# A change to a kernel

A Trainium2 kernel in raw Bass. Each change is traced through the code before it is run; then its result is given, and at the end why.

## The inputs

The reference program's inputs, by name, type and shape:

~~~text
x: float32 [8, 512, 320]
ctx_2048: float32 [8, 1601, 512]
fside_Bx4x4_0: float32 [8, 4, 4]
L0_xattn_w_q: float32 [320, 320]
L0_xattn_w_k: float32 [512, 320]
L0_xattn_w_v: float32 [512, 320]
L0_xattn_w_k_ip: float32 [512, 320]
L0_xattn_w_v_ip: float32 [512, 320]
L0_xattn_w_out: float32 [320, 320]
L0_xattn_b_out: float32 [320]
~~~

## The kernel

This version passes the check below. Parts that the changes do not touch are left out, as marked.

~~~python
import numpy as np
import concourse.bass as bass
from concourse import mybir
from contextlib import ExitStack
FP32 = mybir.dt.float32
F32R = mybir.dt.float32r
ALU = mybir.AluOpType
ACT = mybir.ActivationFunctionType
AX = mybir.AxisListType
B, S, D, C = 8, 512, 320, 512
HEADS, DH = 20, 16
TOKENS = 1601
IPT = 8
TEXT = TOKENS - IPT
KEYS = 1600
GH = 4
NG = HEADS // GH
GR = GH * DH
CT = C // 128
QT = S // 128
FULL = KEYS // 128
TAIL = KEYS - FULL * 128
TAILV = TEXT - FULL * 128
KT = FULL + 1
HALF = KEYS // 2
CHUNK = HALF // 2
QHALF = S // 2
VW = DH + 1
PARTS = 2
STACK = 3 * DH
ROWS = STACK + PARTS
SIDES = 2
SIDE = 128 // SIDES
HEADS_IN_TURN = (2, 0, 3, 1)
RING = 3
# ... lines 36 to 42 stand in the diff
LEAD = 3
CHUNKS = FULL // 4
WIDE = 512
PAIRS = GH // SIDES * QT
NEGS = SIDES * PARTS * PAIRS
PROB_RING = 3
V_RING = 18
SCALE = float(DH) ** -0.5
NEG = -10000.0
GRID_W, GRID_H = 32, 16
V_EARLY = 9
PV_AT = {0: FULL, 2: 0, 3: 1, 4: 2, 6: 3, 7: 4, 8: 5, 10: 6, 11: 7, 12: 8, 14: 9, 15: 10, 16: 11}
# ... lines 55 to 58 left out
        at = 0
# ... lines 60 to 108 left out
def begins(turn):
    return turn is not None and turn[0] == 0
def ends(turn):
    return turn is not None and turn[1] == turn[2]
SPLITS = tuple((("Q", g + 2), ("K", g + 3, 0), ("K", g + 3, 1)) for g in range(NG))
SCALE_AT = (2, 2, 1, 1, 1)
INVERT_AT = 2
def work_order(first, last):
    plan, order = work_plan(first, last), {}
    for g in range(NG):
        for v in range(VISITS):
            if v == NEG_AT and not (last and g == NG - 1):
                order["NEG", g + 1] = len(order)
            piece, turn = plan.get((g, v), (None, None))
            if begins(turn):
                order[piece] = len(order)
# ... lines 125 to 135 stand in the diff
FIRST_WORK = len(work_order(True, False))
LOOP_WORK = len(work_order(False, False))
def tiles_at(v):
    return range(v * BANKS, min(EXPS, (v + 1) * BANKS))
def round_at(group_no, v):
# ... lines 141 to 143 left out
def v_slot(b, t):
    return (b * FULL + t) % V_RING if t < FULL else V_RING
def side_of(head):
    return head // 2, head % 2
def cross_attention(nc, x, x_t, ctx_t, ctx_ip_t, boxes, grid, own_k_rows, own_v_rows, ident, w_q, w_k, w_v, w_k_ip, w_v_ip,
                    w_out, b_out, out):
    scratch_k = nc.dram_tensor("scratch_k", (RING, PARTS, GR, KEYS), FP32, kind="Internal").ap()
    scratch_q = nc.dram_tensor("scratch_q", (RING, PARTS, GR, S), FP32, kind="Internal").ap()
    scratch_r = nc.dram_tensor("scratch_r", (GH, S), FP32, kind="Internal").ap()
    ctx = ExitStack()
    with ctx:
        def sb(name, shape, dt=FP32):
            return ctx.enter_context(nc.sbuf_tensor(name, shape, dt))
        def sem(name):
            return ctx.enter_context(nc.semaphore(name))
        wq = sb("wq", [128, 3, D])
        wk = sb("wk", [128, CT, D])
        wv = sb("wv", [128, CT, D])
        wout = sb("wout", [128, 4, D])
# ... lines 163 to 171 left out
        ctxt = sb("ctxt", [128, CT, KEYS])
        xt = sb("xt", [128, 3, S])
        xres = sb("xres", [128, QT, D])
        k_full = sb("k_full", [128, 2, CHUNK])
        k_parts = sb("k_parts", [128, PARTS, HALF])
        q_full = sb("q_full", [128, QHALF])
        q_parts = sb("q_parts", [128, PARTS, QHALF])
        k_stack = sb("k_stack", [128, RING, GH // SIDES, KEYS])
        k_tail = sb("k_tail", [128, RING, GH // SIDES, SIDES * TAIL])
# ... lines 181 to 194 left out
        kip = sb("kip", [128, NG, B * IPT])
        vip = sb("vip", [128, 3, B * IPT])
        kip_own = sb("kip_own", [128, NG, 8, IPT])
        vip_own = sb("vip_own", [128, 3, 8, IPT])
        s_ip = sb("s_ip", [128, QT, HEADS * IPT])
# ... lines 200 to 203 left out
        wk_ip = early[:, 0:CT * D].rearrange("p (c n) -> p c n", c=CT)
        wv_ip = early[:, CT * D:2 * CT * D].rearrange("p (c n) -> p c n", c=CT)
        ctx_ip = early[:, 2 * CT * D:2 * CT * D + CT * B * IPT].rearrange("p (c n) -> p c n", c=CT)
        exp_bank = ctx.enter_context(nc.psum_tensor("exp_bank", [128, BANKS, 512], FP32))
        max_bank = ctx.enter_context(nc.psum_tensor("max_bank", [128, BANKS, 512], FP32))
# ... lines 209 to 219 stand in the diff
        x_next_loaded = sem("x_next_loaded")
        residual_loaded = sem("residual_loaded")
# ... lines 222 to 227 stand in the diff
        k_stored = sem("k_stored")
# ... lines 229 to 234 stand in the diff
        max_scores = sem("max_scores")
        max_taken = sem("max_taken")
        max_third_taken = sem("max_third_taken")
        neg_step = sem("neg_step")
        neg_loaded = sem("neg_loaded")
# ... lines 240 to 251 left out
        work_full = sem("work_full")
        work_empty = sem("work_empty")
        out_stored = sem("out_stored")
        def work_number(b, piece, first, last):
            local = work_order(first, last)[piece]
            if first:
                return len(PRO) + local
# ... lines 259 to 264 stand in the diff
            for b in range(B):
                body(b, b == 0, b == B - 1)
        def exact(ap):
            return ap.bitcast(F32R)
        def loads_of(n):
            return (n // RING + 1) * LOADS * 16
        block = ctx.enter_context(nc.Block())
        @block.sync
        def _(sp):
            def store_k(n):
                sp.wait_ge(k_split, n * 2 + 2)
                for half in range(2):
                    sp.dma_start(scratch_k[n % RING, :, :, half * HALF:(half + 1) * HALF].rearrange("a r n -> r a n"),
                                 k_parts[half * GR:(half + 1) * GR, :, :]).then_inc(k_stored, 16)
            def store_q(n):
                sp.wait_ge(q_step, n * 2 + 2)
                for half in range(2):
                    sp.dma_start(scratch_q[n % RING, :, :, half * QHALF:(half + 1) * QHALF].rearrange("a r n -> r a n"),
                                 q_parts[half * GR:(half + 1) * GR, :, :]).then_inc(q_stored, 16)
# ... lines 284 to 302 stand in the diff
                for side in range(SIDES):
                    src = scratch_q[slot].rearrange("a (i s c) n -> s a i c n", s=SIDES, c=GH // SIDES)[side]
                    row = side * SIDE
                    for block, part in enumerate(Q_BLOCKS):
                        sp.dma_start(q_stack[row + block * DH:row + (block + 1) * DH, slot, :, :], src[part])\
                          .then_inc(stack_loaded[slot], 16)
            def load_x(b):
                sp.dma_start(xt[:, 0:2, :], x_t[b, 0:256, :].rearrange("(c p) n -> p c n", p=128)).then_inc(x_loaded, 16)
                sp.dma_start(xt[0:64, 2, :], x_t[b, 256:D, :]).then_inc(x_loaded, 16)
            def normalise(group_no):
                sp.wait_ge(o_read, group_no + 1)
                sp.dma_start(sums[:, :], o_sum[DH:128:32, :]).then_inc(sums_loaded, 16)
                sp.wait_ge(recips_ready, group_no + 1)
                sp.dma_start(scratch_r.rearrange("h (c n) -> (h c) n", n=GH * S // 128), recips[:, :])\
                  .then_inc(recips_stored, 16)
                sp.wait_ge(recips_stored, (group_no + 1) * 16)
                sp.dma_start(r_wide[:, :], scratch_r.unsqueeze(1).to_broadcast([GH, 32, S])).then_inc(r_wide_loaded, 16)
            def pack(group_no, g, out_done):
                sp.wait_ge(o_scaled, group_no + 1)
                if out_done is not None:
                    sp.wait_ge(work_full, out_done + 1)
                for h in range(GH):
                    row = (g % 2) * GR + h * DH
                    sp.dma_start(o_t[row:row + DH, g // 2, :], o_sum[h * 32:h * 32 + DH, :]).then_inc(o_packed, 16)
# ... lines 327 to 354 stand in the diff
                for g in range(NG):
                    group_no = b * NG + g
                    if g == 0 and not first:
                        if b > 1:
                            sp.wait_ge(out_stored, (b - 1) * QT * 16)
                        sp.dma_start(xres[:, :, :], x[b - 1].rearrange("(t p) d -> p t d", p=128))\
                          .then_inc(residual_loaded, 16)
                    if group_no:
                        normalise(group_no - 1)
                    if group_no + 2 < B * NG:
                        slot_free(group_no + 2)
# ... lines 366 to 371 stand in the diff
                        store_k(group_no + 3)
                    if g == 1:
                        pack(group_no - 1, 0, None if first else number(("OUT", QT - 1)))
                        if not first:
# ... lines 376 to 379 left out
            sp.dma_start(xres[:, :, :], x[B - 1].rearrange("(t p) d -> p t d", p=128)).then_inc(residual_loaded, 16)
            normalise(B * NG - 1)
            pack(B * NG - 1, NG - 1, None)
            for t in range(QT):
                store_out(B - 1, t, end + t)
            sp.wait_ge(out_stored, B * QT * 16)
        @block.tensor
# ... lines 387 to 419 stand in the diff
            def v_piece(t, ct_range):
                for ct in ct_range:
                    if t < FULL:
                        for at, rows in strips(128):
                            key = t * 128 + at
                            last = nc.tensor.matmul(work_bank[at:at + rows, 0:D], ctxt[:, ct, key:key + rows], wv[:, ct, :],
                                                    start=(ct == 0), stop=(ct == CT - 1))
                    else:
                        for odd in range(2):
                            for at, rows in strips(TAILV):
                                key = FULL * 128 + at
# ... lines 431 to 433 left out
                if ct_range[-1] == CT - 1:
                    last.then_inc(work_full, 1)
            def out_piece(t, k_range, bank=work_bank[:, 0:D], k_end=3):
# ... lines 437 to 441 left out
                if k_range[-1] == k_end:
                    last.then_inc(work_full, 1)
            def negative_piece(group_no):
                pe.wait_ge(neg_step, group_no * 3 + 3)
                nc.tensor.matmul(work_bank[0:NEGS, 0:128], neg_parts[:, :], ident_f[:, :], start=True, stop=True)\
                  .then_inc(work_full, 1)
            def work(b, piece, turn, first, last):
                number = lambda p: work_number(b, p, first, last)
                kind = piece[0]
                if begins(turn):
                    pe.wait_ge(work_empty, number(piece))
                if kind == "K":
                    k_piece(piece[1], piece[2], range(turn[0], turn[1]))
                elif kind == "Q":
                    if piece[1] == 5 and begins(turn):
                        pe.wait_ge(x_next_loaded, (b + 1) * 32)
                    q_piece(piece[1], range(turn[0], turn[1]))
                elif kind == "IP":
                    ip_piece(piece[1], number(("Q", piece[1])), b + (2 if piece[1] >= NG else 1))
                elif kind == "V":
                    if piece[1] == 0 and begins(turn):
                        pe.wait_ge(ctx_next_loaded, (b + 1) * CT * 16)
                    v_piece(piece[1], range(turn[0], turn[1]))
                elif kind == "OUT":
                    if piece[1] == 0 and begins(turn):
                        pe.wait_ge(o_packed, b * NG * 64)
# ... lines 468 to 473 stand in the diff
                                                   wout[:, 1, :], start=True, stop=True)
                    last_mm.then_inc(work_full, 1)
                elif kind == "WB":
                    for at, rows in strips(64):
                        nc.tensor.matmul(work_bank[at:at + rows, 0:D],
                                         vip_own[:, 0, :, :].rearrange("p h t -> p (h t)")[:, at:at + rows],
                                         wout[:, 0, :], start=True, stop=True)
                    nc.tensor.matmul(work_bank[64:96, 0:D], vip_own[0:64, 2, 0:GH, :].rearrange("p h t -> p (h t)"),
                                     wout[0:64, 2, :], start=True, stop=True).then_inc(work_full, 1)
                elif kind == "TA":
# ... lines 484 to 488 left out
                    last_mm.then_inc(work_full, 1)
                elif kind == "TB":
# ... lines 491 to 494 left out
                    last_mm.then_inc(work_full, 1)
            def begin_round(n, r):
                if r == 0:
                    pe.wait_ge(stack_loaded[n % RING], loads_of(n))
# ... lines 499 to 505 left out
            def max_tile(n, r, k):
                i, slot = (r - 1) * BANKS + k, n % RING
                side, at, chunk = i % SIDES, i // (SIDES * CHUNKS), i // SIDES % CHUNKS
# ... lines 509 to 513 left out
            def max_rest(n):
                slot = n % RING
# ... lines 516 to 524 left out
            def max_round(n, r):
# ... lines 526 to 528 left out
                else:
                    for k in range(BANKS - 1):
                        max_tile(n, r, k)
            def max_third(n, r):
                begin_third(n, r)
# ... lines 534 to 539 stand in the diff
                if at < FULL * GH:
                    kt, j = at // GH, at % GH
                    side, c = side_of(HEADS_IN_TURN[j])
                    stack = slice(side * SIDE, side * SIDE + ROWS)
                    nc.tensor.matmul(bank[:, :], exact(k_stack[stack, slot, c, kt * 128:(kt + 1) * 128]),
                                     exact(q_stack[stack, slot, c, :]), start=True, stop=True).then_inc(scores_ready, 1)
                else:
                    j = at - FULL * GH
                    nc.tensor.matmul(bank[:, :], exact(k_tail[0:SIDE + ROWS, slot, j, :]),
                                     exact(q_stack[0:SIDE + ROWS, slot, j, :]), start=True, stop=True).then_inc(scores_ready, 1)
            def pv_tile(group_no, kt):
                b, g = group_no // NG, group_no % NG
                pe.wait_ge(probs_ready, group_no * EXPS + min(EXPS, (kt + 1) * GH))
                if kt == 0:
                    pe.wait_ge(o_read, group_no)
                for h in range(GH):
                    head = g * GH + h
                    p = probs[:, kt % PROB_RING, h, :] if kt < FULL else probs_tail[:, side_of(h)[1], :]
                    last = nc.tensor.matmul(pv_bank[h * 32:h * 32 + VW, :],
# ... lines 559 to 604 stand in the diff
                    pe.wait_ge(consts_loaded, 80)
                    negative_piece(0)
                for _ in range(beside):
                    r = next(rounds)
                    max_round(r // ROUNDS, r % ROUNDS)
                    if r % ROUNDS:
                        max_third(r // ROUNDS, r % ROUNDS)
            def body(b, first, last):
                plan = work_plan(first, last)
                for g in range(NG):
                    group_no = b * NG + g
                    for v in range(VISITS):
# ... lines 617 to 628 left out
                        if v == NEG_AT and group_no + 1 < B * NG:
                            pe.wait_ge(work_empty, work_number(b, ("NEG", g + 1), first, last))
                            negative_piece(group_no + 1)
                        kt = PV_AT.get(v)
                        if kt is not None and (kt < FULL or group_no):
                            if g == 0 and V_EARLY <= kt < FULL:
                                pe.wait_ge(work_empty, work_number(b, ("V", kt), first, last) + 1)
                            if g == 1 and kt == FULL:
                                pe.wait_ge(work_empty, work_number(b, ("V", kt), first, last) + 1)
# ... lines 638 to 641 left out
            pv_tile(B * NG - 1, FULL)
# ... lines 643 to 645 left out
            pe.wait_ge(work_empty, len(PRO) + FIRST_WORK + (B - 2) * LOOP_WORK + len(work_order(False, True)))
            for t in range(QT):
                out_piece(t, (0, 1, 3), out_place(t), 2)
            pe.wait_ge(o_packed, B * NG * 64)
            for t in range(QT):
                out_piece(t, (2,), out_place(t), 2)
        @block.scalar
# ... lines 653 to 668 stand in the diff
                if before >= 0:
                    old_b, old_t = (before // FULL, before % FULL) if t < FULL else (b - 1, FULL)
                    act.wait_ge(pv_done, (old_b * NG + NG - 1) * KT + old_t + 1)
                v = v_ones[:, v_slot(b, t), :].rearrange("p (h d) -> p h d", d=VW)
                w = work_bank[:, 0:D].rearrange("p (h d) -> p h d", d=DH)
                if t < FULL:
                    copy(v[:, :, 0:DH], w[:, :, :]).then_inc(work_empty, 1)
                else:
                    v = v.rearrange("p (g s c) d -> p g s c d", s=SIDES, c=GH // SIDES)
                    w = w.rearrange("p (g s c) d -> p g s c d", s=SIDES, c=GH // SIDES)
                    for side in range(SIDES):
                        rows = slice(side * TAIL, side * TAIL + TAILV)
                        last = copy(v[rows, :, side, :, 0:DH], w[rows, :, side, :, :])
                    last.then_inc(work_empty, 1)
            def negative_copy(group_no, number, first_group):
                act.wait_ge(work_full, number + 1)
# ... lines 685 to 687 left out
                copy(neg_rows[:, :], work_bank[0:rows, 0:128]).then_inc(work_empty, 1)
                act.wait_ge(work_empty, number + 1)
                for side in range(SIDES):
                    first_row = side * SIDE + STACK
                    act.dma_start(q_stack[first_row:first_row + PARTS, group_no % RING, :, :],
                                  neg_rows[side * (rows // SIDES):(side + 1) * (rows // SIDES), :]).then_inc(neg_loaded, 16)
            def exp_tile(group_no, at):
                act.wait_ge(scores_ready, group_no * EXPS + at + 1)
                kt, j = at // GH, at % GH
                if j == 0:
                    if kt == FULL:
                        done = group_no * KT
                    elif kt >= PROB_RING:
                        done = group_no * KT + kt - PROB_RING + 1
                    else:
                        done = (group_no - 1) * KT + kt + FULL - PROB_RING + 1
                    if done > 0:
                        act.wait_ge(pv_done, done)
                dst = probs[:, kt % PROB_RING, HEADS_IN_TURN[j], :] if kt < FULL else probs_tail[:, j, :]
                nc.scalar.activation(dst, exp_bank[:, at % BANKS, :], ACT.Exp, scale=SCALE).then_inc(probs_ready, 1)
            def o_copy(group_no):
# ... lines 709 to 729 stand in the diff
            def body(b, first, last):
                plan = work_plan(first, last)
                for g in range(NG):
                    group_no = b * NG + g
                    for v in range(VISITS):
# ... lines 735 to 738 left out
                        if v == NEG_AT and group_no + 1 < B * NG:
                            negative_copy(group_no + 1, work_number(b, ("NEG", g + 1), first, last), False)
                        if (g, v) == (2, 8):
                            act.wait_ge(ip_step, b * 5 + 3)
                            nc.scalar.activation(s_ip[:, :, :], s_ip[:, :, :], ACT.Exp).then_inc(ip_exp, 1)
                        piece, turn = plan.get((g, v), (None, None))
# ... lines 745 to 753 left out
                        elif kind == "WA":
                            act.wait_ge(work_full, number + 1)
                            copy(wout[64:128, 3, :], work_bank[64:128, 0:D]).then_inc(work_empty, 1)
                        elif kind == "WB":
                            act.wait_ge(work_full, number + 1)
                            copy(wout[0:64, 3, :], work_bank[0:64, 0:D])
                            copy(wout[64:96, 2, :], work_bank[64:96, 0:D]).then_inc(work_empty, 1)
                        elif kind == "TA":
                            act.wait_ge(work_full, number + 1)
                            copy(o_t[:, 3, :], work_bank[:, :]).then_inc(work_empty, 1)
                        elif kind == "TB":
                            act.wait_ge(work_full, number + 1)
                            copy(o_t[64:96, 2, :], work_bank[64:96, :]).then_inc(work_empty, 1)
# ... lines 767 to 769 left out
        def _(dve):
            def ip_scale(g, number):
                dve.wait_ge(work_full, number + 1)
                src = work_bank[:, 0:128].rearrange("p (n f m) -> p n f m", n=2, f=2)
                for half in range(2):
                    last = nc.vector.tensor_scalar(
                        s_ip[:, half * 2:half * 2 + 2, (g % NG) * 32:(g % NG + 1) * 32], src[:, :, half, :], SCALE, None, ALU.mult)
                last.then_inc(work_empty, 1)
            def take_max(n, r):
                count = n * EXPS + SIDES + r * BANKS
                if r == 0:
                    dve.wait_ge(max_scores, count)
                    nc.vector.reduce_max(tile_max[:, :, CHUNKS, :].rearrange("p q s -> p s q"),
                                         max_bank[:, 0:SIDES, :].rearrange("p s (q k) -> p s q k", k=TAIL), AX.X).then_inc(max_taken, 1)
                    return
                i, place = (r - 1) * BANKS, round_place(n, r)
# ... lines 786 to 788 left out
                nc.vector.reduce_max(flat[:, at:at + 2], place[:, 0:2, :], AX.X).then_inc(max_taken, 1)
                dve.wait_ge(max_scores, count)
                nc.vector.reduce_max(flat[:, at + 2:at + 3], place[:, 2, :], AX.X).then_inc(max_third_taken, 1)
# ... lines 792 to 806 left out
            def ip_softmax_1(b, number):
                scores = s_ip[:, :, :].rearrange("p q (h t) -> p q h t", t=IPT)
                m = mask[:, b, :, :]
                dve.wait_ge(work_empty, number + 1)
# ... lines 811 to 827 left out
            def out_add(b, t, number, src):
                dve.wait_ge(work_full, number + 1)
                if t == 0:
                    dve.wait_ge(residual_loaded, b * 16)
                nc.vector.tensor_tensor(xres[:, t, :], src, xres[:, t, :], ALU.add)\
                  .then_inc(work_empty, 1)
            nc.vector.memset(zero[:, :], 0.0).then_inc(cleared, 1)
            nc.vector.memset(wq[64:128, 2, :], 0.0).then_inc(cleared, 1)
            nc.vector.memset(xt[64:128, 2, :], 0.0).then_inc(cleared, 1)
            nc.vector.memset(q_stack[:, :, :, :], 0.0).then_inc(stack_cleared, 1)
            nc.vector.memset(k_tail[:, :, :, :], 0.0).then_inc(mask_step, 1)
            dve.wait_ge(mask_step, 1)
            for side in range(SIDES):
                rows = slice(side * SIDE + SIDE // 2, (side + 1) * SIDE)
                nc.vector.memset(k_tail[rows, :, :, side * TAIL:(side + 1) * TAIL], 1.0).then_inc(stack_cleared, 1)
            nc.vector.memset(k_stack[SIDE // 2:SIDE, :, :, :], 1.0).then_inc(stack_cleared, 1)
            nc.vector.memset(pv_bank[:, :], 0.0).then_inc(cleared, 1)
# ... lines 845 to 847 left out
            nc.vector.memset(v_ones[:, 0:V_RING, DH:HEADS * VW:VW], 1.0).then_inc(cleared, 1)
            for side in range(SIDES):
                nc.vector.memset(v[side * TAIL:side * TAIL + TAILV, :, side, :, DH], 1.0).then_inc(cleared, 1)
            nc.vector.memset(o_t[96:97, 2, :], 1.0).then_inc(cleared, 1)
            nc.vector.memset(neg_parts[:, :], 0.0).then_inc(cleared, 1)
            dve.wait_ge(consts_loaded, 80)
            tests = ((0, 0, ALU.is_ge), (1, 1, ALU.is_ge), (0, 2, ALU.is_le), (1, 3, ALU.is_le))
            step = 2
            for n, (axis, corner, op) in enumerate(tests):
                place = grid_sb[:, axis, :].unsqueeze(1).unsqueeze(3).to_broadcast([128, B, QT, 4])
                limit = box[:, :, :, corner].unsqueeze(2).to_broadcast([128, B, QT, 4])
                nc.vector.tensor_tensor((cmp if n else inside)[:, :, :, :], place, limit, op).then_inc(mask_step, 1)
# ... lines 860 to 866 left out
            nc.vector.tensor_scalar(mask[:, :, :, IPT // 2:IPT], inside[:, :, :, :], -NEG, NEG, ALU.mult, ALU.add)\
              .then_inc(mask_step, 1)
            nc.vector.reduce_max(outside[:, :, :], inside[:, :, :, :], AX.X).then_inc(mask_step, 1)
            dve.wait_ge(mask_step, step + 2)
            nc.vector.tensor_scalar(mask[:, :, :, 0:IPT // 2], outside[:, :, :].unsqueeze(3).to_broadcast([128, B, QT, 4]),
                                    NEG, None, ALU.mult).then_inc(mask_step, 1)
# ... lines 873 to 880 stand in the diff
                    if r == ROUNDS - 1:
                        negative_parts(0)
            def body(b, first, last):
                plan = work_plan(first, last)
                for g in range(NG):
                    group_no = b * NG + g
                    for v in range(VISITS):
# ... lines 888 to 896 left out
                        piece, turn = plan.get((g, v), (None, None))
# ... lines 898 to 911 left out
        def _(pool):
            def split_k(n, c, number):
                pool.wait_ge(work_empty, number + 1)
                if c == 0:
                    pool.wait_ge(k_stored, n * 32)
                part = k_parts[:, :, c * CHUNK:(c + 1) * CHUNK]
                nc.gpsimd.tensor_tensor(exact(part[:, 0, :]), k_full[:, c, :], zero[:, :].to_broadcast([128, CHUNK]), ALU.add)\
                  .then_inc(k_high, 1)
                pool.wait_ge(k_high, n * 2 + c + 1)
                nc.gpsimd.tensor_tensor(exact(part[:, 1, :]), k_full[:, c, :], part[:, 0, :], ALU.subtract).then_inc(k_split, 1)
            def split_q(n, number):
                pool.wait_ge(work_empty, number + 1)
                pool.wait_ge(q_stored, n * 32)
                nc.gpsimd.tensor_tensor(exact(q_parts[:, 0, :]), q_full[:, :], zero[:, :].to_broadcast([128, QHALF]), ALU.add)\
                  .then_inc(q_step, 1)
                pool.wait_ge(q_step, n * 2 + 1)
                nc.gpsimd.tensor_tensor(exact(q_parts[:, 1, :]), q_full[:, :], q_parts[:, 0, :], ALU.subtract).then_inc(q_step, 1)
            def own_k(b):
                src = kip[:, :, b * IPT:(b + 1) * IPT].unsqueeze(2).to_broadcast([128, NG, 8, IPT])
# ... lines 931 to 933 left out
            def own_v(b):
                src = vip[:, :, b * IPT:(b + 1) * IPT]
                nc.gpsimd.tensor_tensor(vip_own[:, 0:2, :, :], src[:, 0:2, :].unsqueeze(2).to_broadcast([128, 2, 8, IPT]),
                                        own_v_sb[:, :].unsqueeze(1).unsqueeze(3).to_broadcast([128, 2, 8, IPT]), ALU.mult)
                nc.gpsimd.tensor_tensor(vip_own[0:64, 2, 0:GH, :], src[0:64, 2, :].unsqueeze(1).to_broadcast([64, GH, IPT]),
                                        own_v_sb[0:64, 0:GH].unsqueeze(2).to_broadcast([64, GH, IPT]), ALU.mult).then_inc(vip_ready, 1)
# ... lines 940 to 942 left out
            def load_ctx(b):
                n = (b - 1) * NG + NG // 2 + 1
                pool.wait_ge(stack_loaded[n % RING], loads_of(n))
                for c in range(CT):
                    pool.dma_start(ctxt[:, c, :], ctx_t[b, c * 128:(c + 1) * 128, :]).then_inc(ctx_next_loaded, 16)
            def load_x(b):
                pool.dma_start(xt[:, 0:2, :], x_t[b, 0:256, :].rearrange("(c p) n -> p c n", p=128)).then_inc(x_next_loaded, 16)
                pool.dma_start(xt[0:64, 2, :], x_t[b, 256:D, :]).then_inc(x_next_loaded, 16)
            pool.dma_start(own_k_sb[:, :], own_k_rows).then_inc(consts_loaded, 16)
            pool.dma_start(own_v_sb[:, :], own_v_rows).then_inc(consts_loaded, 16)
            pool.dma_start(ident_f[:, :], ident).then_inc(consts_loaded, 16)
# ... lines 954 to 970 stand in the diff
                number = lambda piece: work_number(b, piece, first, last)
                for g in range(NG):
                    splits = [p for p in SPLITS[g] if not (last and p[1] > 4)]
                    for n, piece in enumerate(splits):
                        if n == SCALE_AT[g] and (g or not first):
                            scale_o(b * NG + g - 1)
                        if piece[0] == "K":
                            split_k(b * NG + piece[1], piece[2], number(piece))
                        else:
                            split_q(b * NG + piece[1], number(piece))
                            if piece == ("Q", 4) and not last:
# ... lines 982 to 988 left out
                    if g == 2 and not last:
                        pool.wait_ge(work_full, number(("IP", 4)) + 1)
# ... lines 991 to 1003 left out
    rows = np.arange(128)[:, None]
# ... lines 1005 to 1031 left out
~~~

## The check

Each version is built for the chip and then run in the instruction-level simulator with its race detector on. The run must end, and the outputs must be finite and agree with the reference within bounds. A version can fail by a data race, a semaphore race, a deadlock, NaN or inf, wrong values, a read of memory that it has not written, or a refusal by the build. The simulator fills memory that was never written with NaN and refuses most reads of bytes that still belong to an earlier tile. The race detector takes semaphore waits and drains, with what follows from them, as order. Queue order serves between TensorE's matmuls and transposes, except in the row-tile case below; on another engine it does not order a compute instruction's write after an earlier compute instruction's read, whatever the distance. It also counts as data races, when nothing orders them, two engines on one PSUM bank and 32-partition quadrant, reads included; two matmuls from different row tiles of one tiling mode into one bank and quadrant; and two Pool instructions in which different Q7 cores both read or both write the same 16 partitions, the cores being counted from each operand's start partition. A wait on an engine's compute instruction covers its earlier compute instructions. Most reads of SBUF or PSUM bytes last written under another tensor's name are refused, padding included.

## Change 1, to the kernel above

~~~diff
--- before.py
+++ after.py
@@ -36,7 +36,8 @@
 EXPS = FULL * GH + GH // 2
 BLOCKS = (0, 0, 1)
 Q_BLOCKS = (0, 1, 0)
-LOADS = SIDES * (2 * len(BLOCKS) + len(Q_BLOCKS))
+LOADS = SIDES * (len(BLOCKS) + len(Q_BLOCKS))
+TAIL_LOADS = SIDES * len(BLOCKS)
 BANKS = 3
 VISITS = FULL * GH // BANKS + 1
 ROUNDS = VISITS
@@ -125,11 +126,11 @@
     return order
 ALL = (0, 4, 4)
 HALVES = ((0, 2, 4), (2, 4, 4))
-PRO_PLAN = [(p, ALL, 0) for p in (("K", 0, 0), ("K", 0, 1))]
-PRO_PLAN += [(("Q", 0), (0, 3, 3), 0), (("KIP",), ALL, 0), (("IP", 0), ALL, 0), (("K", 1, 0), ALL, 0), (("K", 1, 1), ALL, 0)]
-PRO_PLAN += [(("Q", 1), (0, 3, 3), 0), (("IP", 1), ALL, 0), (("VIP",), ALL, 0)]
+PRO_PLAN = [(p, ALL, 0) for p in (("K", 0, 0), ("K", 0, 1))] + [(("Q", 0), (0, 3, 3), 0)]
+PRO_PLAN += [(p, ALL, 0) for p in (("K", 1, 0), ("K", 1, 1), ("KIP",), ("VIP",), ("IP", 0))] + [(("Q", 1), (0, 3, 3), 0), (("IP", 1), ALL, 0)]
+TWO_PLACES = len(PRO_PLAN)
 PRO_PLAN += [(p, half, 1) for p in [("V", t) for t in range(4)] + [("K", 2, 0), ("K", 2, 1), ("V", 4), ("V", 5)] for half in HALVES]
-PRO_PLAN += [(("V", 6), ALL, 1), (("NEG", 0), ALL, 0), (("V", 7), ALL, 2), (("V", 8), ALL, 1)]
+PRO_PLAN += [(("V", 6), ALL, 1), (("V", 7), ALL, 0), (("NEG", 0), ALL, 0), (("V", 8), HALVES[0], 1), (("V", 8), HALVES[1], 2)]
 assert sum(n for _, _, n in PRO_PLAN) == ROUNDS + LEAD
 PRO = [piece for piece, turn, _ in PRO_PLAN if begins(turn)]
 PRO_ORDER = {p: n for n, p in enumerate(PRO)}
@@ -209,11 +210,11 @@
         pv_bank = ctx.enter_context(nc.psum_tensor("pv_bank", [128, 512], FP32))
         work_bank = ctx.enter_context(nc.psum_tensor("work_bank", [128, 512], FP32))
         weights_ip_loaded = sem("weights_ip_loaded")
-        wk_loaded = sem("wk_loaded")
+        start_loaded = [sem(f"start_loaded{ct}") for ct in range(CT)]
         wq_loaded = sem("wq_loaded")
-        weights_loaded = sem("weights_loaded")
+        wv_loaded = sem("wv_loaded")
+        wout_loaded = sem("wout_loaded")
         consts_loaded = sem("consts_loaded")
-        ctx_first_loaded = sem("ctx_first_loaded")
         ctx_loaded = sem("ctx_loaded")
         x_loaded = sem("x_loaded")
         ctx_next_loaded = sem("ctx_next_loaded")
@@ -222,6 +223,7 @@
         cleared = sem("cleared")
         mask_step = sem("mask_step")
         stack_cleared = sem("stack_cleared")
+        stack_end_cleared = sem("stack_end_cleared")
         k_copied = sem("k_copied")
         k_high = sem("k_high")
         k_split = sem("k_split")
@@ -229,6 +231,7 @@
         q_step = sem("q_step")
         q_stored = sem("q_stored")
         stack_loaded = [sem(f"stack_loaded{slot}") for slot in range(RING)]
+        tail_loaded = [sem(f"tail_loaded{slot}") for slot in range(RING)]
         scores_ready = sem("scores_ready")
         probs_ready = sem("probs_ready")
         pv_done = sem("pv_done")
@@ -259,6 +262,8 @@
             return b * LOOP_WORK + (len(PRO) + FIRST_WORK - LOOP_WORK + local)
         def round_place(n, r):
             return exp_bank if n == 0 and r % 2 else max_bank
+        def piece_place(number):
+            return exp_bank[:, BANKS - 1, :] if number < TWO_PLACES and number % 2 else work_bank[:, :]
         def out_place(t):
             return max_bank[:, t, 0:D] if t < BANKS else work_bank[:, 0:D]
         def batches(body):
@@ -284,19 +289,22 @@
             def slot_free(n):
                 if n >= RING:
                     sp.wait_ge(scores_ready, (n - RING + 1) * EXPS)
+            def k_side(n, side):
+                return scratch_k[n % RING].rearrange("a (i s c) n -> s a i c n", s=SIDES, c=GH // SIDES)[side]
             def load_k(n):
                 sp.wait_ge(k_stored, (n + 1) * 32)
                 slot = n % RING
                 for side in range(SIDES):
-                    src = scratch_k[slot].rearrange("a (i s c) n -> s a i c n", s=SIDES, c=GH // SIDES)[side]
-                    row = side * SIDE
-                    tail = slice(side * TAIL, (side + 1) * TAIL)
                     for block, part in enumerate(BLOCKS):
-                        sp.dma_start(k_stack[row + block * DH:row + (block + 1) * DH, slot, :, :], src[part])\
-                          .then_inc(stack_loaded[slot], 16)
+                        row = side * SIDE + block * DH
+                        sp.dma_start(k_stack[row:row + DH, slot, :, :], k_side(n, side)[part]).then_inc(stack_loaded[slot], 16)
+            def load_tail(n):
+                slot = n % RING
+                for side in range(SIDES):
                     for block, part in enumerate(BLOCKS):
-                        sp.dma_start(k_tail[row + block * DH:row + (block + 1) * DH, slot, :, tail],
-                                     src[part][:, :, FULL * 128:KEYS]).then_inc(stack_loaded[slot], 16)
+                        row = side * SIDE + block * DH
+                        sp.dma_start(k_tail[row:row + DH, slot, :, side * TAIL:(side + 1) * TAIL],
+                                     k_side(n, side)[part][:, :, FULL * 128:KEYS]).then_inc(tail_loaded[slot], 16)
             def load_q(n):
                 sp.wait_ge(q_stored, (n + 1) * 32)
                 slot = n % RING
@@ -327,28 +335,25 @@
             def store_out(b, t, number):
                 sp.wait_ge(work_empty, number + 1)
                 sp.dma_start(out[b, t * 128:(t + 1) * 128, :], xres[:, t, :]).then_inc(out_stored, 16)
-            sp.dma_start(wk[:, :, :], w_k.rearrange("(c p) n -> p c n", p=128)).then_inc(wk_loaded, 16)
+            chunk = lambda a, c: a.rearrange("p (f c n) -> p f c n", f=2, c=2)[:, :, c, :]
             for c in range(2):
                 for ct in range(CT):
-                    chunk = lambda a: a.rearrange("p (f c n) -> p f c n", f=2, c=2)[:, :, c, :]
-                    sp.dma_start(chunk(ctxt[:, ct, :]), chunk(ctx_t[0, ct * 128:(ct + 1) * 128, :]))\
-                      .then_inc(ctx_loaded if c else ctx_first_loaded, 16)
+                    sp.dma_start(chunk(ctxt[:, ct, :], c), chunk(ctx_t[0, ct * 128:(ct + 1) * 128, :], c))\
+                      .then_inc(ctx_loaded if c else start_loaded[ct], 16)
             sp.dma_start(wq[:, 0:2, :], w_q[0:256, :].rearrange("(c p) n -> p c n", p=128)).then_inc(wq_loaded, 16)
             sp.dma_start(wq[0:64, 2, :], w_q[256:D, :]).then_inc(wq_loaded, 16)
             load_x(0)
-            sp.dma_start(ctx_ip, ctx_ip_t.rearrange("(c p) n -> p c n", p=128)).then_inc(weights_ip_loaded, 16)
-            sp.dma_start(wk_ip, w_k_ip.rearrange("(c p) n -> p c n", p=128)).then_inc(weights_ip_loaded, 16)
-            sp.dma_start(wv_ip, w_v_ip.rearrange("(c p) n -> p c n", p=128)).then_inc(weights_ip_loaded, 16)
-            sp.dma_start(wv[:, :, :], w_v.rearrange("(c p) n -> p c n", p=128)).then_inc(weights_loaded, 16)
-            sp.dma_start(wout[:, 0:2, :], w_out[0:256, :].rearrange("(c p) n -> p c n", p=128)).then_inc(weights_loaded, 16)
-            sp.dma_start(wout[0:64, 2, :], w_out[256:D, :]).then_inc(weights_loaded, 16)
-            sp.dma_start(wout[96:97, 2, :], b_out.unsqueeze(0)).then_inc(weights_loaded, 16)
-            sp.wait_ge(stack_cleared, 5)
             for n in range(2):
                 store_k(n)
+                store_q(n)
+                sp.wait_ge(stack_cleared, 4)
+                sp.wait_ge(stack_end_cleared, 1)
                 load_k(n)
-                store_q(n)
                 load_q(n)
+                load_tail(n)
+            sp.dma_start(wout[:, 0:2, :], w_out[0:256, :].rearrange("(c p) n -> p c n", p=128)).then_inc(wout_loaded, 16)
+            sp.dma_start(wout[0:64, 2, :], w_out[256:D, :]).then_inc(wout_loaded, 16)
+            sp.dma_start(wout[96:97, 2, :], b_out.unsqueeze(0)).then_inc(wout_loaded, 16)
             store_k(2)
             def body(b, first, last):
                 number = lambda piece: work_number(b, piece, first, last)
@@ -366,6 +371,7 @@
                         load_k(group_no + 2)
                         store_q(group_no + 2)
                         load_q(group_no + 2)
+                        load_tail(group_no + 2)
                     if group_no and g != 1:
                         pack(group_no - 1, (g - 1) % NG, None)
                     if group_no + 3 < B * NG:
@@ -387,33 +393,35 @@
         def _(pe):
             def strips(rows):
                 return [(at, min(32, rows - at)) for at in range(0, rows, 32)]
-            def k_piece(g, c, ct_range):
+            def k_piece(g, c, ct_range, place=work_bank):
                 for ct in ct_range:
+                    if g == 0 and c == 0:
+                        pe.wait_ge(start_loaded[ct], 32)
                     for half in range(2):
                         keys = half * HALF + c * CHUNK
                         for at, rows in strips(GR):
                             dims = (g % NG) * GR + at
-                            last = nc.tensor.matmul(work_bank[half * GR + at:half * GR + at + rows, 0:CHUNK],
+                            last = nc.tensor.matmul(place[half * GR + at:half * GR + at + rows, 0:CHUNK],
                                                     wk[:, ct, dims:dims + rows], ctxt[:, ct, keys:keys + CHUNK],
                                                     start=(ct == 0), stop=(ct == CT - 1))
                 if ct_range[-1] == CT - 1:
                     last.then_inc(work_full, 1)
-            def q_piece(g, ct_range):
+            def q_piece(g, ct_range, place=work_bank):
                 for ct in ct_range:
                     for half in range(2):
                         for at, rows in strips(GR):
                             dims = (g % NG) * GR + at
-                            last = nc.tensor.matmul(work_bank[half * GR + at:half * GR + at + rows, 0:QHALF],
+                            last = nc.tensor.matmul(place[half * GR + at:half * GR + at + rows, 0:QHALF],
                                                     wq[:, ct, dims:dims + rows], xt[:, ct, half * QHALF:(half + 1) * QHALF],
                                                     start=(ct == 0), stop=(ct == 2))
                 if ct_range[-1] == 2:
                     last.then_inc(work_full, 1)
-            def ip_piece(g, q_number, kip_count):
+            def ip_piece(g, q_number, kip_count, place=work_bank):
                 pe.wait_ge(work_empty, q_number + 1)
                 pe.wait_ge(kip_ready, kip_count)
                 for n in range(2):
                     for at, rows in strips(128):
-                        last = nc.tensor.matmul(work_bank[at:at + rows, n * 64:(n + 1) * 64],
+                        last = nc.tensor.matmul(place[at:at + rows, n * 64:(n + 1) * 64],
                                                 q_full[:, n * 128 + at:n * 128 + at + rows],
                                                 kip_own[:, g % NG, :, :].rearrange("p h t -> p (h t)"), start=True, stop=True)
                 last.then_inc(work_full, 1)
@@ -468,6 +476,7 @@
                     out_piece(piece[1], range(turn[0], turn[1]))
                 elif kind == "WA":
                     pe.wait_ge(vip_ready, b + 1)
+                    pe.wait_ge(wout_loaded, 48)
                     for at, rows in strips(64):
                         last_mm = nc.tensor.matmul(work_bank[64 + at:64 + at + rows, 0:D],
                                                    vip_own[:, 1, :, :].rearrange("p h t -> p (h t)")[:, at:at + rows],
@@ -534,6 +543,8 @@
                 max_tile(n, r, BANKS - 1)
             def exp_tile(n, at):
                 slot, bank = n % RING, exp_bank[:, at % BANKS, :]
+                if at == FULL * GH:
+                    pe.wait_ge(tail_loaded[slot], (n // RING + 1) * TAIL_LOADS * 16)
                 before = n * EXPS + at - (BANKS if at >= 2 else 2)
                 if before >= 0:
                     pe.wait_ge(probs_ready, before + 1)
@@ -559,46 +570,46 @@
                                             v_ones[:, v_slot(b, kt), head * VW:(head + 1) * VW], p,
                                             start=(kt == 0), stop=(kt == FULL))
                 last.then_inc(pv_done, 1)
-            def ip_keys():
+            def ip_keys(place):
                 for g in range(NG):
                     for half in range(2):
                         for ct in range(CT):
-                            last = nc.tensor.matmul(work_bank[half * GR:(half + 1) * GR, g * 64:(g + 1) * 64],
+                            last = nc.tensor.matmul(place[half * GR:(half + 1) * GR, g * 64:(g + 1) * 64],
                                                     wk_ip[:, ct, g * GR:(g + 1) * GR], ctx_ip[:, ct, :],
                                                     start=(ct == 0), stop=(ct == CT - 1))
                 last.then_inc(work_full, 1)
-            def ip_values():
+            def ip_values(place):
                 for m, rows in enumerate((128, 128, 64)):
                     for ct in range(CT):
-                        last = nc.tensor.matmul(work_bank[0:rows, m * 64:(m + 1) * 64],
+                        last = nc.tensor.matmul(place[0:rows, m * 64:(m + 1) * 64],
                                                 wv_ip[:, ct, m * 128:m * 128 + rows], ctx_ip[:, ct, :],
                                                 start=(ct == 0), stop=(ct == CT - 1))
                 last.then_inc(work_full, 1)
             rounds = iter(range(ROUNDS + LEAD))
-            pe.wait_ge(wk_loaded, 16)
-            pe.wait_ge(ctx_first_loaded, CT * 16)
             for piece, turn, beside in PRO_PLAN:
                 number = PRO_ORDER[piece]
-                if number and begins(turn):
-                    pe.wait_ge(work_empty, number)
+                place = piece_place(number)
+                before = number - 1 if number < TWO_PLACES else number
+                if before > 0 and begins(turn):
+                    pe.wait_ge(work_empty, before)
                 if piece[0] == "K":
                     if piece == ("K", 0, 1):
                         pe.wait_ge(ctx_loaded, CT * 16)
-                    k_piece(piece[1], piece[2], range(turn[0], turn[1]))
+                    k_piece(piece[1], piece[2], range(turn[0], turn[1]), place)
                 elif piece[0] == "Q":
                     pe.wait_ge(wq_loaded, 32)
                     pe.wait_ge(x_loaded, 32)
                     pe.wait_ge(cleared, 3)
-                    q_piece(piece[1], range(turn[0], turn[1]))
+                    q_piece(piece[1], range(turn[0], turn[1]), place)
                 elif piece[0] == "KIP":
                     pe.wait_ge(weights_ip_loaded, 48)
-                    ip_keys()
+                    ip_keys(place)
                 elif piece[0] == "IP":
-                    ip_piece(piece[1], PRO_ORDER["Q", piece[1]], 1)
+                    ip_piece(piece[1], PRO_ORDER["Q", piece[1]], 1, place)
                 elif piece[0] == "VIP":
-                    ip_values()
+                    ip_values(place)
                 elif piece[0] == "V":
-                    pe.wait_ge(weights_loaded, 64)
+                    pe.wait_ge(wv_loaded, 16)
                     v_piece(piece[1], range(turn[0], turn[1]))
                 else:
                     pe.wait_ge(cleared, 9)
@@ -653,16 +664,16 @@
         def _(act):
             def copy(dst, src):
                 return nc.scalar.activation(dst, src, ACT.Copy)
-            def k_copy(n, c, number):
+            def k_copy(n, c, number, place=work_bank):
                 act.wait_ge(work_full, number + 1)
                 if n:
                     act.wait_ge(k_split, (n - 1) * 2 + c + 1)
-                copy(k_full[:, c, :], work_bank[:, 0:CHUNK]).then_inc(work_empty, 1)
-            def q_copy(n, number):
+                copy(k_full[:, c, :], place[:, 0:CHUNK]).then_inc(work_empty, 1)
+            def q_copy(n, number, place=work_bank):
                 act.wait_ge(work_full, number + 1)
                 if n:
                     act.wait_ge(q_step, n * 2)
-                copy(q_full[:, :], work_bank[:, 0:QHALF]).then_inc(work_empty, 1)
+                copy(q_full[:, :], place[:, 0:QHALF]).then_inc(work_empty, 1)
             def v_copy(b, t, number):
                 act.wait_ge(work_full, number + 1)
                 before = b * FULL + t - V_RING if t < FULL else (b - 1) * FULL + FULL - 1
@@ -709,21 +720,34 @@
                 act.wait_ge(pv_done, (group_no + 1) * KT)
                 act.wait_ge(o_packed, group_no * 64)
                 copy(o_sum[:, :], pv_bank[:, :]).then_inc(o_read, 1)
+            for ct in range(CT):
+                act.dma_start(wk[:, ct, :], w_k[ct * 128:(ct + 1) * 128, :]).then_inc(start_loaded[ct], 16)
             for piece in PRO:
                 number = PRO_ORDER[piece]
+                place = piece_place(number)
                 if piece[0] == "K":
-                    k_copy(piece[1], piece[2], number)
+                    k_copy(piece[1], piece[2], number, place)
                 elif piece[0] == "Q":
-                    q_copy(piece[1], number)
+                    q_copy(piece[1], number, place)
+                    if piece[1] == 0:
+                        act.dma_start(wv[:, :, :], w_v.rearrange("(c p) n -> p c n", p=128)).then_inc(wv_loaded, 16)
                 elif piece[0] == "KIP":
                     act.wait_ge(work_full, number + 1)
-                    copy(kip[:, :, :].rearrange("p g n -> p (g n)"), work_bank[:, 0:D]).then_inc(work_empty, 1)
+                    copy(kip[:, :, :].rearrange("p g n -> p (g n)"), place[:, 0:D]).then_inc(work_empty, 1)
                 elif piece[0] == "VIP":
                     act.wait_ge(work_full, number + 1)
-                    copy(vip[:, 0:2, :].rearrange("p m n -> p (m n)"), work_bank[:, 0:128])
-                    copy(vip[0:64, 2, :], work_bank[0:64, 128:192]).then_inc(work_empty, 1)
-                    act.wait_ge(cleared, 9)
+                    copy(vip[:, 0:2, :].rearrange("p m n -> p (m n)"), place[:, 0:128])
+                    copy(vip[0:64, 2, :], place[0:64, 128:192]).then_inc(work_empty, 1)
+                elif piece[0] == "IP":
+                    act.wait_ge(work_full, number + 1)
+                    src = place[:, 0:128].rearrange("p (n f m) -> p n f m", n=2, f=2)
+                    for half in range(2):
+                        last = nc.scalar.activation(s_ip[:, half * 2:half * 2 + 2, piece[1] * 32:(piece[1] + 1) * 32], src[:, :, half, :],
+                                                    ACT.Copy, scale=SCALE)
+                    last.then_inc(work_empty, 1)
                 elif piece[0] == "V":
+                    if piece[1] == 0:
+                        act.wait_ge(cleared, 9)
                     v_copy(0, piece[1], number)
                 elif piece[0] == "NEG":
                     negative_copy(0, number, True)
@@ -873,8 +897,6 @@
             dve.wait_ge(mask_step, step + 3)
             rounds = iter(range(ROUNDS + LEAD))
             for piece, turn, beside in PRO_PLAN:
-                if piece[0] == "IP":
-                    ip_scale(piece[1], PRO_ORDER[piece])
                 for _ in range(beside):
                     r = next(rounds)
                     take_max(r // ROUNDS, r % ROUNDS)
@@ -954,17 +976,24 @@
             pool.dma_start(grid_sb[:, :, :], grid).then_inc(consts_loaded, 16)
             pool.dma_start(box[:, :, :, :].rearrange("p b m k -> p (b m k)"),
                            boxes.rearrange("b m k -> (b m k)").partition_broadcast(128)).then_inc(consts_loaded, 16)
-            nc.gpsimd.memset(k_stack[SIDE + SIDE // 2:128, :, :, :], 1.0).then_inc(stack_cleared, 1)
-            pool.wait_ge(consts_loaded, 80)
-            pool.wait_ge(stack_cleared, 5)
+            nc.gpsimd.memset(k_stack[SIDE + SIDE // 2:128, :, :, :], 1.0).then_inc(stack_end_cleared, 1)
+            pool.dma_start(ctx_ip, ctx_ip_t.rearrange("(c p) n -> p c n", p=128)).then_inc(weights_ip_loaded, 16)
+            pool.dma_start(wk_ip, w_k_ip.rearrange("(c p) n -> p c n", p=128)).then_inc(weights_ip_loaded, 16)
+            pool.dma_start(wv_ip, w_v_ip.rearrange("(c p) n -> p c n", p=128)).then_inc(weights_ip_loaded, 16)
+            pool.wait_ge(stack_end_cleared, 1)
             pool.wait_ge(cleared, 1)
             for g in range(2):
-                if g == 1:
+                if g == 0:
+                    for c in range(2):
+                        split_k(0, c, PRO_ORDER["K", 0, c])
+                    split_q(0, PRO_ORDER["Q", 0])
+                    for c in range(2):
+                        split_k(1, c, PRO_ORDER["K", 1, c])
+                else:
+                    pool.wait_ge(consts_loaded, 80)
                     pool.wait_ge(work_empty, PRO_ORDER["KIP",] + 1)
                     own_k(0)
-                for c in range(2):
-                    split_k(g, c, PRO_ORDER["K", g, c])
-                split_q(g, PRO_ORDER["Q", g])
+                    split_q(1, PRO_ORDER["Q", 1])
             for c in range(2):
                 split_k(2, c, PRO_ORDER["K", 2, c])
             def body(b, first, last):
~~~

### Trace

1. Hunks in order.
- `LOADS` drops from 18 to 2*(3+3) = 12 and `TAIL_LOADS` = 6 is new.
- `PRO_PLAN` is reordered, with `TWO_PLACES` = 10.
- `weights_loaded`, `wk_loaded` and `ctx_first_loaded` become `start_loaded[4]`, `wv_loaded` and `wout_loaded`. New semaphores are `stack_end_cleared` and `tail_loaded[3]`.
- `piece_place` puts odd pieces below 10 in `exp_bank` bank 2.
- `load_k` is split into `load_k` and `load_tail` on SP, and SP's prologue order changes. The body gains `load_tail(group_no + 2)`.
- PE pieces take a `place`. WA waits on `wout_loaded`. `exp_tile` waits on `tail_loaded`. Prologue waits are loosened by one.
- ACT takes places, issues the `wk` and `wv` DMAs, and does IP scaling instead of DVE.
- Pool issues the IP loads, and its `own_k(0)` moves behind the splits of K(1,0) and K(1,1).

2. Plan count. ROUNDS = 17 and LEAD = 3 need 20 rounds. The halves give 16, V6 1, V7 0, NEG 0, V8 1 + 2: total 20. Numbers are K00 0, K01 1, Q0 2, K10 3, K11 4, KIP 5, VIP 6, IP0 7, Q1 8, IP1 9, V0 10, …, V6 18, V7 19, NEG0 20, V8 21.

3. Can two pieces collide in one bank? Since `exp_bank` holds the odd numbers 1, 3, 7, 9 and 5, KIP(5) is there and VIP(6) is in `work_bank`. Piece n waits `work_empty >= n-1`, so piece n-2 has been read. Piece 1 needs no wait. Piece 9 waits for 8, which covers piece 7. V0 waits for 10, so everything is emptied before round 1 of group 0 uses `exp_bank`. ACT now makes every prologue `work_empty` increment, in order, so no count can be met by another engine. This closes.

4. IP on ACT: `src` is [128,2,2,32], each half [128,2,32], and the destination `s_ip[:, half*2:half*2+2, g*32:...]` matches. ACT may read PSUM. q_full is safe: Q1's copy waits `work_full >= 9`, after IP0 (number 7) has read it. IP0 needs `kip_ready`. Pool reaches `own_k(0)` after splits numbered 0 to 4 and `work_empty >= 6`, none of which depend on IP0. No cycle there.

5. Is NEG0 reachable? It needs `neg_step` 3, from DVE after round 16. PE issues rounds 0 to 15 beside the halves and round 16 after V6, then V7, then NEG0. DVE iterates the same list. It is reachable.

6. Start loads. `start_loaded[ct]` gets 16 from ACT (`wk`) and 16 from SP (`ctxt`); PE waits for 32 each in K00. Later K pieces have g above 0 or c = 1, after these waits. `wv_loaded` 16 precedes V. `wout` gets 3 DMAs, so 48, waited for at WA. Whether every other `wout` reader follows WA lies in `work_plan`, which is left out.

7. Clears. DVE increments `stack_cleared` for q_stack 1, k_tail sides 2, k_stack 1: total 4. Pool's memset has its own semaphore. SP waits for both before the loads. ACT's `cleared >= 9` moved to V0, still before NEG0's DMA. These counts agree.

8. Load counts. `load_k` gives 2*3 and `load_q` 2*3, so 12 increments of 16 = `loads_of(0)` = 192. `load_tail` gives 6, so 96, as `exp_tile` waits. Could the next use of `tail_loaded[slot]` blur that wait? `load_tail(n+3)` follows `slot_free`, with `scores_ready >= (n+1)*EXPS`, hence after PE's tail wait. Clean. Does `max_rest` read `k_tail`? Its lines are left out. `k_stack` is loaded over all 1600 keys though `exp_tile` and `max_tile` use only 1536, which points to `k_stack`.

9. The other end of `load_tail` is its source, `scratch_k[n % RING]`. It is read by `sp.dma_start(k_tail[...], k_side(n, side)[part][...])` and rewritten by `store_k(n+3)` in the same slot. What orders the rewrite after the read? Take n = 1: `load_tail(1)` is in the prologue, and `store_k(4)` writes `scratch_k[1]` in group 1. Between them SP waits on `o_read`, `recips_ready`, `recips_stored`, `scores_ready >= (3-3+1)*50 = 50`, `k_stored >= 128`, `q_step >= 8`, `q_stored >= 128`, and `k_split >= 10`.

10. For the `k_stack` loads, `o_read >= 1` suffices: ACT waited for `pv_done` 13, and PE issued `pv_tile(0, FULL)` in group 1 after round 0 of group 1, whose `begin_round` waited for `stack_loaded[1]`. Before the change this semaphore also counted the tail DMAs, so the tail reads were covered. Now they raise `tail_loaded[1]` only.

11. The sole wait on `tail_loaded` is PE's, in `exp_tile` at `at == FULL * GH` = 48. With `tiles_at(v)` = 3v.., tile 48 of group 1 falls at visit 16, the last. `scores_ready >= 50` covers group 0 only. `o_read >= 1` comes from the start of group 1. What remains is `k_split >= 10`: Pool split K(4,1) after `work_empty`, after PE's K piece. That orders the tail DMA only if K(n+3,1) ends on PE after tile 48 of group n, in every group.

12. The visits of K pieces are in the omitted `work_plan`. Other printed constraints bind V pieces too: the tail V piece of group 0 must be emptied by group 1's visit 0, and V6 to V8 of the next batch need slots that `pv_done` of group 4 frees (`before = b*FULL + t - V_RING`). A K piece ending at visit 16 in all groups is therefore implausible. In a middle group, n = 20, the same waits appear: `scores_ready >= 20*50`, nothing on `tail_loaded[2]`. The last such store is n = 36.

13. Does SP's queue order help? Both are DMAs from SP, and the Trainium skill's DMA page says two DMAs through the same engine are not ordered and that completion is not FIFO per issuing engine; only the completion semaphore orders them. Off TensorE, the check likewise does not order a compute instruction's write after an earlier compute instruction's read by queue. So the DRAM write of `store_k(n+3)` is unordered against the tail read of `load_tail(n)`. In time the read is long finished, so values would likely be right, but the detector sees no edge.

14. Reverse direction: `load_tail(n)` follows `load_k(n)`'s wait `k_stored >= (n+1)*32` on SP, so reading fresh scratch is ordered. The `k_tail` overwrite is ordered by `slot_free`. Only the write after read on `scratch_k` stays open.

15. Weighing: bank sharing, counts and prologue waits close. No deadlock, build refusal or unwritten read appears. The one fault followed through is the lost coverage of the tail loads' DRAM reads before `store_k(n+3)`, subject to the unseen placement of K pieces. The forecast is a data race on `scratch_k`.

Verdict before the run: it fails with a data race (chance of passing: 27 in 100).

### Result

The version passed the check. It also gave the right result on a Trainium2 chip.

## Why change 1 passed

A near version failed with a data race:

~~~text
RaceCondition: Serialization hazard (Pool instruction with Q7 core 0 writing SBUF partitions 96-111 then Pool instruction with Q7 core 6 writing SBUF partitions 96-111): the earlier instruction is Pool instruction #10 and engine Pool is only synchronized with Pool instructions through #4 when the current instruction issues; two Q7 cores both reading, or both writing, the same 16 SBUF partitions at the same time can corrupt data and hang the Pool engine (seen on trn2 hardware). Make the Pool engine wait for the earlier instruction's completion before it issues the current one.
Earlier instruction:
[cut]
~~~

From that version to this one:

~~~diff
--- before.py
+++ after.py
@@ -224,4 +224,5 @@
         mask_step = sem("mask_step")
         stack_cleared = sem("stack_cleared")
+        stack_end_cleared = sem("stack_end_cleared")
         k_copied = sem("k_copied")
         k_high = sem("k_high")
@@ -346,5 +347,6 @@
                 store_k(n)
                 store_q(n)
-                sp.wait_ge(stack_cleared, 5)
+                sp.wait_ge(stack_cleared, 4)
+                sp.wait_ge(stack_end_cleared, 1)
                 load_k(n)
                 load_q(n)
@@ -975,8 +977,9 @@
             pool.dma_start(box[:, :, :, :].rearrange("p b m k -> p (b m k)"),
                            boxes.rearrange("b m k -> (b m k)").partition_broadcast(128)).then_inc(consts_loaded, 16)
-            nc.gpsimd.memset(k_stack[SIDE + SIDE // 2:128, :, :, :], 1.0).then_inc(stack_cleared, 1)
+            nc.gpsimd.memset(k_stack[SIDE + SIDE // 2:128, :, :, :], 1.0).then_inc(stack_end_cleared, 1)
             pool.dma_start(ctx_ip, ctx_ip_t.rearrange("(c p) n -> p c n", p=128)).then_inc(weights_ip_loaded, 16)
             pool.dma_start(wk_ip, w_k_ip.rearrange("(c p) n -> p c n", p=128)).then_inc(weights_ip_loaded, 16)
             pool.dma_start(wv_ip, w_v_ip.rearrange("(c p) n -> p c n", p=128)).then_inc(weights_ip_loaded, 16)
+            pool.wait_ge(stack_end_cleared, 1)
             pool.wait_ge(cleared, 1)
             for g in range(2):
~~~

The easiest break is on Pool. The memset of `k_stack[SIDE + SIDE // 2:128, :, :, :]` starts at partition 96. Counted from that start, Q7 core 0 writes 96-111. `split_k` then writes `k_parts` over 128 partitions from 0, where core 6 owns 96-111. Pool program order does not hold the cores together.

The deciding rule is in the check and the message, and the Trainium skill's GPSIMD page agrees that consecutive Pool instructions are no barrier. `pool.wait_ge(stack_end_cleared, 1)` closes it before the first split.

The near version lacked that line. Among its printed waits there, `cleared` is raised by DVE and `split_k`'s `work_empty` by ACT. The message reports core 0 then core 6 writing 96-111; the pair is likely this memset and the first `split_k` write. The old kernel was protected by `pool.wait_ge(stack_cleared, 5)`, which counted the memset.

The separate semaphore lets Pool wait for its own memset without DVE's four clears. SP still waits for both, 4 and 1.

The `scratch_k` rewrite is likely ordered by `sp.wait_ge(recips_stored, (group_no + 1) * 16)`. In group n, from group 1 on, `normalise(n - 1)` issues that DMA on SP after `load_tail(n)` and before `store_k(n + 3)`. Group 0 has no `normalise`; there the likely order is the `k_stored` wait of `load_k(2)`, which covers the DMAs of `store_k(2)`, issued after `load_tail(0)`.

The trace in hindsight. Steps 11 to 13 went wrong; the last sentence of step 14 and the forecast of step 15 rest on them. Step 9 rightly lists `recips_stored`, `k_stored` and `q_stored` among SP's waits, yet step 11 weighs only `scores_ready`, `o_read` and `k_split`. It was assumed that only `tail_loaded` can show that the tail reads are over. The check says that a wait on an engine's compute instruction covers its earlier compute instructions; these are DMAs. The `recips` DMA spans 128 partitions, and by the skill's DMA page that gives all 16 SDMA engines; on each, within one queue, a later completion means that earlier descriptors have finished reading. Step 13 quoted the absence of order without a wait, though a wait stands there. Step 12 called a placement "implausible" with the plan unseen, which is no evidence.

No step visited the real risk. Step 7 records that "Pool's memset has its own semaphore" and checks SP's counts, but not Pool's own wait. The start partition 96 against `k_parts` from 0, with the removed `pool.wait_ge(stack_cleared, 5)`, showed what `pool.wait_ge(stack_end_cleared, 1)` is for.

To carry over. When a change removes or splits a wait on Pool, count the Q7 cores from each operand's start partition and find the completion wait or drain between any two Pool instructions, neighbours or not, in which different cores both read or both write the same 16 partitions. When a DMA gets its own semaphore, test every later same-queue DMA wait before the reuse, with its engine count, before calling the reuse unordered.
